# A change to a kernel

A Trainium2 kernel in Tile. Each change is traced through the code before it is run; then its result is given, and at the end why.

## The inputs

From the reference program:

~~~python
kernel_name = 'mk_cond_seq_d1_seqx_r2_82b53c'
~~~

The reference program's inputs, by name, type and shape:

~~~text
x: float32 [32, 128, 512]
cond_1024: float32 [32, 512]
mask_BxS_bk0: bool [32, 128]
L0_cond_ada_w: float32 [512, 1536]
L0_cond_ada_b: float32 [1536]
L0_cond_ssm_w1: float32 [512, 512]
L0_cond_ssm_b1: float32 [512]
L0_cond_ssm_w2: float32 [512, 512]
L0_cond_ssm_b2: float32 [512]
L0_cond_bwd_w1: float32 [512, 512]
L0_cond_bwd_b1: float32 [512]
L0_cond_bwd_w2: float32 [512, 512]
L0_cond_bwd_b2: float32 [512]
L0_cond_ffada_w: float32 [512, 1536]
L0_cond_ffada_b: float32 [1536]
L0_cond_ff_w1: float32 [512, 1024]
L0_cond_ff_b1: float32 [1024]
L0_cond_ff_w2: float32 [1024, 512]
L0_cond_ff_b2: float32 [512]
~~~

## The kernel

This version passes the check below.

~~~python
from contextlib import ExitStack
import concourse.bass as bass
import concourse.tile as tile
from concourse import mybir
from concourse.bass import ts
from concourse.masks import make_identity
from concourse._compat import with_exitstack
F32 = mybir.dt.float32
I32 = mybir.dt.int32
U8 = mybir.dt.uint8
BF16 = mybir.dt.bfloat16
AF = mybir.ActivationFunctionType
ALU = mybir.AluOpType
AX = mybir.AxisListType
EPS = 1e-6
FAR = 8192.0
@with_exitstack
def kernel_body(
    ctx: ExitStack,
    tc: tile.TileContext,
    x: bass.AP,
    cond: bass.AP,
    mask: bass.AP,
    ada_w: bass.AP,
    ada_b: bass.AP,
    ssm_w1: bass.AP,
    ssm_b1: bass.AP,
    ssm_w2: bass.AP,
    ssm_b2: bass.AP,
    bwd_w1: bass.AP,
    bwd_b1: bass.AP,
    bwd_w2: bass.AP,
    bwd_b2: bass.AP,
    ffada_w: bass.AP,
    ffada_b: bass.AP,
    ff_w1: bass.AP,
    ff_b1: bass.AP,
    ff_w2: bass.AP,
    ff_b2: bass.AP,
    out: bass.AP,
):
    nc = tc.nc
    B, S, D = x.shape
    P = 128
    assert S == P
    G = 4
    NG = B // G
    KC = D // P
    FF = ff_w1.shape[1]
    HC = FF // P
    NS = 512
    NH = NS // 2
    NC = NS // P
    assert 2 * D == FF and G * S == 512 and D == 512 and B == 32
    T = B * S
    x_rows = x.rearrange("b s d -> (b s) d")
    out_rows = out.rearrange("b s d -> (b s) d")
    const = ctx.enter_context(tc.tile_pool(name="const", bufs=1))
    xp = ctx.enter_context(tc.tile_pool(name="xp", bufs=2 * G + 2))
    xnp = ctx.enter_context(tc.tile_pool(name="xnp", bufs=G + 2))
    xtp = ctx.enter_context(tc.tile_pool(name="xtp", bufs=2))
    hp = ctx.enter_context(tc.tile_pool(name="hp", bufs=2 * HC))
    tp = ctx.enter_context(tc.tile_pool(name="tp", bufs=4))
    stp = ctx.enter_context(tc.tile_pool(name="stp", bufs=4))
    dram = ctx.enter_context(tc.tile_pool(name="dram", bufs=1, space=bass.MemoryType.DRAM))
    ps_t = ctx.enter_context(tc.tile_pool(name="ps_t", bufs=2, space=bass.MemoryType.PSUM))
    ps_h = ctx.enter_context(tc.tile_pool(name="ps_h", bufs=3, space=bass.MemoryType.PSUM))
    ps_o = ctx.enter_context(tc.tile_pool(name="ps_o", bufs=3, space=bass.MemoryType.PSUM))
    early = ExitStack()
    adap = early.enter_context(tc.tile_pool(name="adap", bufs=KC))
    gsp = early.enter_context(tc.tile_pool(name="gsp", bufs=2))
    mask_u8 = const.tile([B, S], U8, name="mask_u8")
    nc.scalar.dma_start(mask_u8, mask)
    t_sb = tp.tile([B, D], F32, tag="t", name="t_sb")
    nc.sync.dma_start(t_sb, cond)
    def broadcast_rows(t, vec, queue):
        n = vec.shape[0] // D
        each = t.shape[0] // n
        for j in range(n):
            queue.dma_start(
                t[j * each : (j + 1) * each, :],
                vec[ts(j, D)].rearrange("(o d) -> o d", o=1).to_broadcast([each, D]),
            )
    def load_ada(w, which):
        rows = []
        for k in range(KC):
            t = adap.tile([P, 3 * D], F32, tag="ada", name=f"ada_{which}_{k}")
            nc.sync.dma_start(t, w[ts(k, P), :])
            rows.append(t)
        return rows
    modb_a = gsp.tile([3 * B, D], F32, tag="modb", name="modb_a", bufs=1)
    broadcast_rows(modb_a, ada_b, nc.scalar)
    n_bias = 2 * KC + HC
    bias_rows = const.tile([n_bias, P], F32, name="bias_rows")
    at = 0
    col = {}
    for key, vec in (("ssm1", ssm_b1), ("bwd1", bwd_b1), ("ff1", ff_b1)):
        n = vec.shape[0] // P
        nc.scalar.dma_start(bias_rows[at : at + n, :], vec.rearrange("(c p) -> c p", p=P))
        col[key] = at
        at += n
    w1 = const.tile([P, KC, FF], F32, name="w1")
    w2 = const.tile([P, HC, D], F32, name="w2")
    fw1 = const.tile([P, KC, FF], F32, name="fw1")
    fw2 = const.tile([P, HC, D], F32, name="fw2")
    ada_a = load_ada(ada_w, "a")
    for j, w in enumerate((ssm_w1, bwd_w1)):
        nc.sync.dma_start(w1[:, :, ts(j, D)], w.rearrange("(k p) f -> p k f", p=P))
    for j, w in enumerate((ssm_w2, bwd_w2)):
        nc.sync.dma_start(w2[:, ts(j, KC), :], w.rearrange("(k p) f -> p k f", p=P))
    b2 = const.tile([P, D], F32, name="b2")
    b2b = tp.tile([P, D], F32, tag="t", name="b2b")
    fb2 = const.tile([P, D], F32, name="fb2")
    modb_f = gsp.tile([3 * B, D], F32, tag="modb", name="modb_f", bufs=1)
    for t, vec in ((b2, ssm_b2), (b2b, bwd_b2), (modb_f, ffada_b), (fb2, ff_b2)):
        broadcast_rows(t, vec, nc.sync)
    def statistics(src, name):
        n = len(src)
        mv = stp.tile([P, n, 2], F32, tag=f"mv{n}", name=f"mv_{name}")
        for i in range(n):
            st = stp.tile([P, 6], F32, tag="st", name=f"st_{name}_{i}")
            nc.vector.bn_stats(st, src[i])
            nc.vector.bn_aggr(mv[:, i, :], st)
        ve = stp.tile([P, n], F32, tag=f"ve{n}", name=f"ve_{name}")
        nc.vector.tensor_scalar(ve, mv[:, :, 1], EPS, None, ALU.add)
        rstd = stp.tile([P, n], F32, tag=f"rstd{n}", name=f"rstd_{name}")
        nc.gpsimd.tensor_tensor(rstd, ve, half[:, :n], ALU.pow)
        return mv, rstd
    def normalise(src, name):
        mv, rstd = statistics(src, name)
        tiles = []
        for i in range(len(src)):
            t = xnp.tile([P, D], F32, tag="xn", name=f"xn_{name}_{i}")
            nc.vector.tensor_scalar(
                t, src[i], mv[:, i, 0:1], rstd[:, i : i + 1], ALU.subtract, ALU.mult
            )
            tiles.append(t)
        return tiles
    def modulated_slots(src, picked, c, mod, name):
        scale = of_slots(picked, c, mod, 1, ps_o, "o", f"sc_{name}")
        shift = of_slots(picked, c, mod, 0, ps_h, "h", f"sh_{name}")
        mv, rstd = statistics([src], name)
        t = xnp.tile([P, D], F32, tag="xn", name=f"xn_{name}")
        nc.vector.scalar_tensor_tensor(t, src, mv[:, 0, 0:1], scale, ALU.subtract, ALU.mult)
        nc.vector.scalar_tensor_tensor(t, t, rstd, shift, ALU.mult, ALU.add)
        return t
    def transposed_slots(xn, dst, name):
        ptr = ps_t.tile([P, 512], F32, tag="tr", name=f"ptr_{name}")
        for k in range(KC):
            nc.tensor.transpose(ptr[:, ts(k, P)], xn[:, ts(k, P)], ident)
        nc.scalar.copy(dst, ptr.rearrange("p (k s) -> p k s", s=P))
    def hidden(xT, n, w, bcol, func, name):
        h = []
        for f in range(HC):
            ph = ps_h.tile([P, 512], F32, tag="h", name=f"ph_{name}_{f}")
            for k in range(KC):
                nc.tensor.matmul(
                    ph[:, :n], w[:, k, ts(f, P)], xT[:, k, :], start=(k == 0), stop=(k == KC - 1)
                )
            t = hp.tile([P, G * S], F32, tag="h", name=f"h_{name}_{f}")
            nc.scalar.activation(
                t[:, :n], ph[:, :n], func, bias=biasT[:, bcol + f : bcol + f + 1]
            )
            h.append(t)
        return h
    def project(i, h, w, bias, gate, name):
        po = ps_o.tile([P, 512], F32, tag="o", name=f"po_{name}_{i}")
        for f in range(HC):
            nc.tensor.matmul(po, h[f][:, ts(i, P)], w[:, f, :], start=(f == 0), stop=(f == HC - 1))
        t = tp.tile([P, D], F32, tag="t", name=f"t_{name}_{i}")
        nc.vector.tensor_tensor(t, po, bias, ALU.add)
        nc.vector.tensor_tensor(t, t, gate, ALU.mult)
        return t
    def pick_slots(h):
        part = ts(h, NH)
        nc.vector.tensor_scalar(inside[:, part], slot_row[:, part], behind, None, ALU.is_lt)
        nc.vector.scalar_tensor_tensor(
            pick[:, part], slot_row[:, part], first, inside[:, part], ALU.is_ge, ALU.mult
        )
    def tokens_of(picked, slots, n, name):
        pl = ps_t.tile([P, 512], F32, tag="tr", name=f"pl_{name}")
        for c in range(n):
            nc.tensor.matmul(pl[:, ts(c, S)], picked[:B, ts(c, P)], rank, start=True, stop=True)
        view = pl[:, : n * S].rearrange("p (c s) -> p c s", s=S)
        before = stp.tile([P, n, S - 1], F32, tag=f"before{n}", name=f"before_{name}", bufs=1)
        nc.vector.tensor_tensor(
            before,
            view[:, :, : S - 1],
            slots.unsqueeze(2).to_broadcast([P, n, S - 1]),
            ALU.is_le,
        )
        token = stp.tile([P, n], F32, tag=f"token{n}", name=f"token_{name}", bufs=1)
        nc.vector.tensor_reduce(token, before, axis=AX.X, op=ALU.add)
        token_i = const.tile([P, n], I32, name=f"token_i_{name}")
        nc.vector.tensor_tensor(token_i, token, view[:, :, S - 1], ALU.add)
        return token_i
    def gather(dst, token_col):
        nc.gpsimd.indirect_dma_start(
            out=dst,
            out_offset=None,
            in_=x_rows,
            in_offset=bass.IndirectOffsetOnAxis(ap=token_col, axis=0),
        )
    xc = []
    def find_slots(h):
        part = slice(h * NC // 2, (h + 1) * NC // 2)
        return tokens_of(pick[:, ts(h, NH)], slot_col[:, part], NC // 2, f"s{h}")
    def gather_slots(token_i):
        for c in range(NC // 2):
            t = xp.tile([P, D], F32, tag="x", name=f"xc_{len(xc)}")
            gather(t, token_i[:, c : c + 1])
            xc.append(t)
    def modulation(rows, modb, which):
        nc.vector.tensor_scalar(modb[B : 2 * B], modb[B : 2 * B], 1.0, None, ALU.add)
        pm = ps_o.tile([P, 512], F32, tag="o", name=f"pm_{which}")
        for k in range(KC):
            for j in range(3):
                nc.tensor.matmul(
                    pm[ts(j, B), :],
                    sT[:, k, :],
                    rows[k][:, ts(j, D)],
                    start=(k == 0),
                    stop=(k == KC - 1),
                )
        mod = const.tile([3 * B, D], F32, name=f"mod_{which}")
        nc.vector.tensor_tensor(mod, pm[: 3 * B, :], modb, ALU.add)
        return mod
    def of_slots(picked, c, mod, j, pool, tag, name):
        t = pool.tile([P, 512], F32, tag=tag, name=name)
        nc.tensor.matmul(
            t, picked[ts(j, B), ts(c, P)], mod[ts(j, B), :], start=True, stop=True
        )
        return t
    gates = {}
    def prepared(h):
        xT = xtp.tile([P, KC, NS], F32, tag="xT", name=f"xT_s{h}")[:, :, :NH]
        for c in range(NC // 2):
            at = h * (NC // 2) + c
            t = modulated_slots(xc[at], pick, at, mod1, f"s{at}")
            gate = of_slots(pick, at, mod1, 2, ps_o, "o", f"gate_s{at}")
            transposed_slots(t, xT[:, :, ts(c, P)], f"s{at}")
            gates[at] = gsp.tile([P, D], F32, tag="gs", name=f"gs_{at}")
            nc.scalar.copy(gates[at], gate)
        return xT
    def finish_slots(h, h1):
        for c in range(NC // 2):
            at = h * (NC // 2) + c
            t = project(c, h1, w2, b2, gates[at], f"s{at}")
            nc.vector.tensor_tensor(t, t, xc[at], ALU.add)
            nc.sync.dma_start(x1_rows[ts(at, P), :], t)
    biasT = const.tile([P, n_bias], F32, name="biasT")
    x1_rows = dram.tile([NS, D], F32, name="x1_rows")
    opening = ExitStack()
    opening.enter_context(
        tc.manual_schedule(
            engines={
                mybir.EngineType.PE,
                mybir.EngineType.DVE,
                mybir.EngineType.Activation,
                mybir.EngineType.Pool,
            }
        )
    )
    ident = const.tile([P, P], F32, name="ident")
    make_identity(nc, ident)
    upper = const.tile([B, 2, 4, B], BF16, name="upper")
    nc.vector.memset(upper, 1.0)
    for j, op in enumerate((ALU.is_gt, ALU.is_ge)):
        nc.gpsimd.affine_select(
            out=upper[:, j],
            in_=upper[:, j],
            compare_op=op,
            fill=0.0,
            base=0,
            pattern=[[0, 4], [1, B]],
            channel_multiplier=-1,
        )
    lower = const.tile([P, P], BF16, name="lower")
    nc.vector.memset(lower, 1.0)
    nc.gpsimd.affine_select(
        out=lower,
        in_=lower,
        compare_op=ALU.is_ge,
        fill=0.0,
        base=0,
        pattern=[[1, P]],
        channel_multiplier=-1,
    )
    slot_row = const.tile([P, NS], F32, name="slot_row")
    nc.gpsimd.iota(
        slot_row,
        pattern=[[1, NS]],
        base=0,
        channel_multiplier=0,
        allow_small_or_imprecise_dtypes=True,
    )
    slot_col = const.tile([P, NC], F32, name="slot_col")
    nc.gpsimd.iota(
        slot_col,
        pattern=[[P, NC]],
        base=0,
        channel_multiplier=1,
        allow_small_or_imprecise_dtypes=True,
    )
    rank = const.tile([B, S], F32, name="rank")
    nc.gpsimd.iota(
        rank[:, S - 1 : S],
        pattern=[[0, 1]],
        base=0,
        channel_multiplier=S,
        allow_small_or_imprecise_dtypes=True,
    )
    half = const.tile([P, G], F32, name="half")
    nc.vector.memset(half, -0.5)
    mask_f = const.tile([B, S], F32, name="mask_f")
    nc.vector.tensor_copy(mask_f, mask_u8)
    count = const.tile([B, 1], BF16, name="count")
    with nc.allow_low_precision(reason="whole numbers up to 128"):
        nc.vector.tensor_reduce(count, mask_f, axis=AX.X, op=ALU.add)
    pb = ps_t.tile([P, 512], F32, tag="tr", name="pb")
    nc.tensor.transpose(pb[:, :B], mask_f, ident[:B, :B])
    for j in range(2):
        nc.tensor.matmul(
            pb[:, B + j : B + j + 1],
            upper[:, j].rearrange("p c b -> p (c b)"),
            count,
            start=True,
            stop=True,
        )
    edges = const.tile([P, 2], F32, name="edges")
    nc.vector.tensor_copy(edges, pb[:, B : B + 2])
    first, behind = (edges[:, j : j + 1] for j in range(2))
    maskT = const.tile([P, B], BF16, name="maskT")
    nc.vector.tensor_copy(maskT, pb[:, :B])
    pg = ps_t.tile([P, 512], F32, tag="tr", name="pg")
    nc.tensor.matmul(pg[:B, :S], maskT, lower, start=True, stop=True)
    inside = tp.tile([P, NS], F32, tag="t", name="inside")
    pick = const.tile([P, NS], F32, name="pick")
    pick_slots(0)
    nc.vector.tensor_scalar(rank[:, : S - 1], pg[:B, : S - 1], first[:B], None, ALU.add)
    token_i = find_slots(0)
    s_sb = tp.tile([B, D], F32, tag="t", name="s_sb")
    nc.scalar.activation(s_sb, t_sb, AF.Silu)
    warm = stp.tile([1, 1], F32, tag="warm", name="warm", bufs=1)
    nc.scalar.activation(warm, s_sb[0:1, 0:1], AF.Gelu)
    sT = const.tile([P, KC, B], F32, name="sT")
    ptr = ps_t.tile([P, 512], F32, tag="tr", name="ptr_s")
    for k in range(KC):
        nc.tensor.transpose(ptr[:, ts(k, B)], s_sb[:, ts(k, P)], ident[:B, :B])
    nc.scalar.copy(sT.rearrange("p k b -> p (k b)"), ptr[:, : KC * B])
    gather_slots(token_i)
    pick_slots(1)
    every = const.tile([B, 2, P], BF16, name="every")
    nc.vector.memset(every, 1.0)
    nc.gpsimd.affine_select(
        out=every[:, 1],
        in_=every[:, 1],
        compare_op=ALU.is_gt,
        fill=0.0,
        base=2 * G,
        pattern=[[0, P]],
        channel_multiplier=-1,
    )
    mod1 = modulation(ada_a, modb_a, "a")
    xT_s = prepared(0)
    token_i = find_slots(1)
    gather_slots(token_i)
    ptr = ps_t.tile([P, 512], F32, tag="tr", name="ptr_b")
    nc.tensor.transpose(ptr[:, :n_bias], bias_rows, ident[:n_bias, :n_bias])
    nc.scalar.copy(biasT, ptr[:, :n_bias])
    h1 = hidden(xT_s, NH, w1, col["ssm1"], AF.Gelu, "s0")
    xT_s = prepared(1)
    nc.vector.tensor_tensor(b2, b2, b2b, ALU.add)
    finish_slots(0, h1)
    slot_of = const.tile([B, S], F32, name="slot_of")
    nc.vector.tensor_scalar(slot_of, pg[:B, :S], first[:B], -1.0 - FAR, ALU.add, ALU.add)
    nc.vector.tensor_tensor(slot_of, slot_of, mask_f, ALU.mult)
    nc.vector.tensor_scalar(slot_of, slot_of, FAR, None, ALU.add)
    pp = ps_t.tile([P, 512], F32, tag="tr", name="pp")
    nc.tensor.transpose(pp[:, :B], slot_of, ident[:B, :B])
    slot_i = const.tile([P, B], I32, name="slot_i")
    nc.vector.tensor_copy(slot_i, pp[:, :B])
    ffada_f = load_ada(ffada_w, "f")
    nc.sync.dma_start(fw1, ff_w1.rearrange("(k p) f -> p k f", p=P))
    nc.sync.dma_start(fw2, ff_w2.rearrange("(k p) f -> p k f", p=P))
    mod2 = modulation(ffada_f, modb_f, "f")
    modT = const.tile([P, KC, 3 * B], F32, name="modT")
    ptr = ps_t.tile([P, 512], F32, tag="tr", name="ptr_mod")
    for k in range(KC):
        nc.tensor.transpose(
            ptr[:, ts(k, 3 * B)], mod2[:, ts(k, P)], ident[: 3 * B, : 3 * B]
        )
    nc.vector.tensor_copy(modT.rearrange("p k c -> p (k c)"), ptr[:, : KC * 3 * B])
    gate_rows = dram.tile([B, D], F32, name="gate_rows")
    nc.gpsimd.dma_start(gate_rows, mod2[2 * B : 3 * B, :])
    pt = ps_t.tile([P, 512], F32, tag="tr", name="pt")
    for j in range(2):
        nc.tensor.matmul(pt[:, j : j + 1], every[:, j], count, start=True, stop=True)
    totals = const.tile([P, 2], F32, name="totals")
    nc.vector.tensor_copy(totals, pt[:, :2])
    total = totals[:, 0:1]
    start_at = const.tile([P, 1], F32, name="start_at")
    nc.vector.tensor_scalar(
        start_at, totals[:, 1:2], float(NH), -float(NS - NH), ALU.is_gt, ALU.mult
    )
    nc.vector.tensor_scalar(start_at, start_at, float(NS), None, ALU.add)
    more_f = const.tile([P, 1], F32, name="more_f")
    nc.vector.tensor_tensor(more_f, total, start_at, ALU.subtract)
    nc.vector.tensor_scalar(more_f, more_f, float(P - 1), 0.0, ALU.add, ALU.max)
    more_i = const.tile([P, 1], I32, name="more_i")
    nc.vector.tensor_copy(more_i, more_f)
    nc.vector.tensor_scalar(more_i, more_i, 7, None, ALU.logical_shift_right)
    row_l = const.tile([P, P], F32, name="row_l")
    nc.vector.tensor_scalar(row_l, slot_row[:, :P], start_at, None, ALU.add)
    col_l = const.tile([P, 1], F32, name="col_l")
    nc.vector.tensor_scalar(col_l, slot_col[:, 0:1], start_at, None, ALU.add)
    early.close()
    gp = ctx.enter_context(tc.tile_pool(name="gp", bufs=2))
    def load_x(g):
        tiles = []
        for i in range(G):
            b = g * G + i
            t = xp.tile([P, D], F32, tag="x", name=f"x_{g}_{i}")
            nc.sync.dma_start(t, x[b])
            tiles.append(t)
        return tiles
    def take_first_half(g, tiles):
        slots = NH if g < 2 else NS
        for i in range(G):
            b = g * G + i
            nc.gpsimd.indirect_dma_start(
                out=tiles[i],
                out_offset=None,
                in_=x1_rows[:slots, :],
                in_offset=bass.IndirectOffsetOnAxis(ap=slot_i[:, b : b + 1], axis=0),
                bounds_check=slots - 1,
                oob_is_err=False,
            )
    def transposed(g, xn):
        xT = xtp.tile([P, KC, G * S], F32, tag="xT", name=f"xT_{g}")
        for k in range(KC):
            ptr = ps_t.tile([P, 512], F32, tag="tr", name=f"ptr_{g}_{k}")
            for i in range(G):
                nc.tensor.transpose(ptr[:, ts(i, P)], xn[i][:, ts(k, P)], ident)
            for i in range(G):
                b = g * G + i
                nc.scalar.activation(
                    xT[:, k, ts(i, P)],
                    ptr[:, ts(i, P)],
                    AF.Identity,
                    bias=modT[:, k, b : b + 1],
                    scale=modT[:, k, B + b : B + b + 1],
                )
        return xT
    def gate_tiles(g):
        t = gp.tile([P, G, D], F32, tag="gate", name=f"gate_{g}")
        nc.gpsimd.dma_start(
            t, gate_rows[g * G : (g + 1) * G, :].unsqueeze(0).to_broadcast([P, G, D])
        )
        return t
    xt = load_x(0)
    take_first_half(0, xt)
    h1 = hidden(xT_s, NH, w1, col["ssm1"], AF.Gelu, "s1")
    xT = transposed(0, normalise(xt, "0"))
    finish_slots(1, h1)
    opening.close()
    for g in range(NG):
        if g + 1 < NG:
            xt_next = load_x(g + 1)
            take_first_half(g + 1, xt_next)
        gate = gate_tiles(g)
        h2 = hidden(xT, G * S, fw1, col["ff1"], AF.Gelu_apprx_tanh, f"f{g}")
        if g + 1 < NG:
            xT = transposed(g + 1, normalise(xt_next, f"{g + 1}"))
        for i in range(G):
            t = project(i, h2, fw2, fb2, gate[:, i, :], f"f{g}")
            nc.vector.tensor_tensor(xt[i], xt[i], t, ALU.add)
            nc.sync.dma_start(out[g * G + i], xt[i])
        if g + 1 < NG:
            xt = xt_next
    more = nc.values_load(
        more_i[0:1, 0:1],
        min_val=0,
        max_val=(T - NH) // P,
        skip_runtime_bounds_check_because="it is (the masked tokens - start + 127) / 128, at least 0",
    )
    with tc.For_i(0, more, 1):
        in_l = stp.tile([P, P], F32, tag="in_l", name="in_l", bufs=1)
        nc.vector.tensor_scalar(in_l, row_l, behind, None, ALU.is_lt)
        pick_l = stp.tile([P, P], F32, tag="pick_l", name="pick_l", bufs=1)
        nc.vector.scalar_tensor_tensor(pick_l, row_l, first, in_l, ALU.is_ge, ALU.mult)
        tok_i = tokens_of(pick_l, col_l, 1, "l")
        none = stp.tile([P, 1], F32, tag="none", name="none", bufs=1)
        nc.vector.tensor_scalar(none, col_l, total, FAR, ALU.is_ge, ALU.mult)
        to_i = stp.tile([P, 1], I32, tag="to_i", name="to_i", bufs=1)
        nc.vector.tensor_tensor(to_i, none, tok_i, ALU.add)
        xl = xp.tile([P, D], F32, tag="x", name="xl")
        gather(xl, tok_i)
        for half_no, (mod, wa, wb, bias, bcol, func) in enumerate(
            (
                (mod1, w1, w2, b2, col["ssm1"], AF.Gelu),
                (mod2, fw1, fw2, fb2, col["ff1"], AF.Gelu_apprx_tanh),
            )
        ):
            xn_l = modulated_slots(xl, pick_l, 0, mod, f"l{half_no}")
            xT_l = xtp.tile([P, KC, P], F32, tag="xTl", name=f"xT_l{half_no}", bufs=1)
            transposed_slots(xn_l, xT_l, f"l{half_no}")
            h_l = hidden(xT_l, P, wa, bcol, func, f"l{half_no}")
            gate_l = of_slots(pick_l, 0, mod, 2, ps_h, "h", f"gate_l{half_no}")
            t = project(0, h_l, wb, bias, gate_l, f"l{half_no}")
            nc.vector.tensor_tensor(xl, xl, t, ALU.add)
        nc.gpsimd.indirect_dma_start(
            out=out_rows,
            out_offset=bass.IndirectOffsetOnAxis(ap=to_i, axis=0),
            in_=xl,
            in_offset=None,
            bounds_check=T - 1,
            oob_is_err=False,
        )
        nc.vector.tensor_scalar(row_l, row_l, float(P), None, ALU.add)
        nc.vector.tensor_scalar(col_l, col_l, float(P), None, ALU.add)
_INS = [
    "x",
    "cond_1024",
    "mask_BxS_bk0",
    "L0_cond_ada_w",
    "L0_cond_ada_b",
    "L0_cond_ssm_w1",
    "L0_cond_ssm_b1",
    "L0_cond_ssm_w2",
    "L0_cond_ssm_b2",
    "L0_cond_bwd_w1",
    "L0_cond_bwd_b1",
    "L0_cond_bwd_w2",
    "L0_cond_bwd_b2",
    "L0_cond_ffada_w",
    "L0_cond_ffada_b",
    "L0_cond_ff_w1",
    "L0_cond_ff_b1",
    "L0_cond_ff_w2",
    "L0_cond_ff_b2",
]
_OUTS = [((32, 128, 512), "float32")]
def kernel(**inputs):
    import numpy as _np
    import concourse.bacc as _bacc
    import concourse.tile as _tile
    from concourse import mybir as _mybir
    from concourse.bass_utils import run_bass_kernel_spmd as _run
    nc = _bacc.Bacc("TRN2", target_bir_lowering=False, num_devices=1)
    arrays, args = {}, []
    for name in _INS:
        a = _np.ascontiguousarray(inputs[name])
        arrays[f"in_{name}_dram"] = a
        args.append(nc.dram_tensor(f"in_{name}_dram", a.shape, _mybir.dt.from_np(a.dtype), kind="ExternalInput").ap())
    for i, (shape, dtype) in enumerate(_OUTS):
        dt = _mybir.dt.from_np(_np.dtype(dtype))
        args.append(nc.dram_tensor(f"out_{i}_dram", shape, dt, kind="ExternalOutput").ap())
    with _tile.TileContext(nc) as tc:
        kernel_body(tc, *args)
    r = _run(nc, [arrays], core_ids=[0])
    got = tuple(r.results[0][f"out_{i}_dram"] for i in range(len(_OUTS)))
    return got[0]
~~~

## The check

Each version is built for the chip and then run in the instruction-level simulator with its race detector on. The run must end, and the outputs must be finite and agree with the reference within bounds. A version can fail by a data race, a semaphore race, a deadlock, NaN or inf, wrong values, a read of memory that it has not written, or a refusal by the build. The simulator fills memory that was never written with NaN and refuses most reads of bytes that still belong to an earlier tile. Tile gives a tile its slot at its first write; tiles of one tag take their slots in the order in which the code first writes them, while other ready work may be reordered; a deadlock over slots is found when the kernel is built.

## Change 1, to the kernel above

~~~diff
--- before.py
+++ after.py
@@ -67,7 +67,7 @@
     ps_h = ctx.enter_context(tc.tile_pool(name="ps_h", bufs=3, space=bass.MemoryType.PSUM))
     ps_o = ctx.enter_context(tc.tile_pool(name="ps_o", bufs=3, space=bass.MemoryType.PSUM))
     early = ExitStack()
-    adap = early.enter_context(tc.tile_pool(name="adap", bufs=KC))
+    adap = early.enter_context(tc.tile_pool(name="adap", bufs=1))
     gsp = early.enter_context(tc.tile_pool(name="gsp", bufs=2))
     mask_u8 = const.tile([B, S], U8, name="mask_u8")
     nc.scalar.dma_start(mask_u8, mask)
@@ -81,39 +81,28 @@
                 t[j * each : (j + 1) * each, :],
                 vec[ts(j, D)].rearrange("(o d) -> o d", o=1).to_broadcast([each, D]),
             )
-    def load_ada(w, which):
-        rows = []
+    def load_ada(w, which, split):
+        t = adap.tile([P, KC, 3 * D], F32, tag="ada", name=f"ada_{which}")
         for k in range(KC):
-            t = adap.tile([P, 3 * D], F32, tag="ada", name=f"ada_{which}_{k}")
-            nc.sync.dma_start(t, w[ts(k, P), :])
-            rows.append(t)
-        return rows
+            nc.sync.dma_start(t[:, k, :split], w[ts(k, P), :split])
+        if split < 3 * D:
+            nc.sync.dma_start(
+                t[:, :, split:], w[:, split:].rearrange("(k p) d -> p k d", p=P)
+            )
+        return t
     modb_a = gsp.tile([3 * B, D], F32, tag="modb", name="modb_a", bufs=1)
-    broadcast_rows(modb_a, ada_b, nc.scalar)
     n_bias = 2 * KC + HC
     bias_rows = const.tile([n_bias, P], F32, name="bias_rows")
-    at = 0
-    col = {}
-    for key, vec in (("ssm1", ssm_b1), ("bwd1", bwd_b1), ("ff1", ff_b1)):
-        n = vec.shape[0] // P
-        nc.scalar.dma_start(bias_rows[at : at + n, :], vec.rearrange("(c p) -> c p", p=P))
-        col[key] = at
-        at += n
+    col = {"ssm1": 0, "bwd1": KC, "ff1": 2 * KC}
     w1 = const.tile([P, KC, FF], F32, name="w1")
     w2 = const.tile([P, HC, D], F32, name="w2")
     fw1 = const.tile([P, KC, FF], F32, name="fw1")
     fw2 = const.tile([P, HC, D], F32, name="fw2")
-    ada_a = load_ada(ada_w, "a")
+    ada_a = load_ada(ada_w, "a", 2 * D)
     for j, w in enumerate((ssm_w1, bwd_w1)):
         nc.sync.dma_start(w1[:, :, ts(j, D)], w.rearrange("(k p) f -> p k f", p=P))
     for j, w in enumerate((ssm_w2, bwd_w2)):
         nc.sync.dma_start(w2[:, ts(j, KC), :], w.rearrange("(k p) f -> p k f", p=P))
-    b2 = const.tile([P, D], F32, name="b2")
-    b2b = tp.tile([P, D], F32, tag="t", name="b2b")
-    fb2 = const.tile([P, D], F32, name="fb2")
-    modb_f = gsp.tile([3 * B, D], F32, tag="modb", name="modb_f", bufs=1)
-    for t, vec in ((b2, ssm_b2), (b2b, bwd_b2), (modb_f, ffada_b), (fb2, ff_b2)):
-        broadcast_rows(t, vec, nc.sync)
     def statistics(src, name):
         n = len(src)
         mv = stp.tile([P, n, 2], F32, tag=f"mv{n}", name=f"mv_{name}")
@@ -136,9 +125,7 @@
             )
             tiles.append(t)
         return tiles
-    def modulated_slots(src, picked, c, mod, name):
-        scale = of_slots(picked, c, mod, 1, ps_o, "o", f"sc_{name}")
-        shift = of_slots(picked, c, mod, 0, ps_h, "h", f"sh_{name}")
+    def modulated(src, scale, shift, name):
         mv, rstd = statistics([src], name)
         t = xnp.tile([P, D], F32, tag="xn", name=f"xn_{name}")
         nc.vector.scalar_tensor_tensor(t, src, mv[:, 0, 0:1], scale, ALU.subtract, ALU.mult)
@@ -149,9 +136,9 @@
         for k in range(KC):
             nc.tensor.transpose(ptr[:, ts(k, P)], xn[:, ts(k, P)], ident)
         nc.scalar.copy(dst, ptr.rearrange("p (k s) -> p k s", s=P))
-    def hidden(xT, n, w, bcol, func, name):
+    def hidden(xT, n, w, bcol, func, name, parts=range(HC)):
         h = []
-        for f in range(HC):
+        for f in parts:
             ph = ps_h.tile([P, 512], F32, tag="h", name=f"ph_{name}_{f}")
             for k in range(KC):
                 nc.tensor.matmul(
@@ -210,44 +197,34 @@
             t = xp.tile([P, D], F32, tag="x", name=f"xc_{len(xc)}")
             gather(t, token_i[:, c : c + 1])
             xc.append(t)
-    def modulation(rows, modb, which):
-        nc.vector.tensor_scalar(modb[B : 2 * B], modb[B : 2 * B], 1.0, None, ALU.add)
-        pm = ps_o.tile([P, 512], F32, tag="o", name=f"pm_{which}")
+    def modulation(pm, mod, ada, modb, lo, hi):
         for k in range(KC):
-            for j in range(3):
+            for j in range(lo, hi):
                 nc.tensor.matmul(
                     pm[ts(j, B), :],
                     sT[:, k, :],
-                    rows[k][:, ts(j, D)],
+                    ada[:, k, ts(j, D)],
                     start=(k == 0),
                     stop=(k == KC - 1),
                 )
-        mod = const.tile([3 * B, D], F32, name=f"mod_{which}")
-        nc.vector.tensor_tensor(mod, pm[: 3 * B, :], modb, ALU.add)
-        return mod
+        rows = slice(lo * B, hi * B)
+        nc.vector.tensor_tensor(mod[rows], pm[rows], modb[rows], ALU.add)
     def of_slots(picked, c, mod, j, pool, tag, name):
         t = pool.tile([P, 512], F32, tag=tag, name=name)
         nc.tensor.matmul(
             t, picked[ts(j, B), ts(c, P)], mod[ts(j, B), :], start=True, stop=True
         )
         return t
-    gates = {}
-    def prepared(h):
-        xT = xtp.tile([P, KC, NS], F32, tag="xT", name=f"xT_s{h}")[:, :, :NH]
-        for c in range(NC // 2):
-            at = h * (NC // 2) + c
-            t = modulated_slots(xc[at], pick, at, mod1, f"s{at}")
-            gate = of_slots(pick, at, mod1, 2, ps_o, "o", f"gate_s{at}")
-            transposed_slots(t, xT[:, :, ts(c, P)], f"s{at}")
-            gates[at] = gsp.tile([P, D], F32, tag="gs", name=f"gs_{at}")
-            nc.scalar.copy(gates[at], gate)
-        return xT
-    def finish_slots(h, h1):
-        for c in range(NC // 2):
-            at = h * (NC // 2) + c
-            t = project(c, h1, w2, b2, gates[at], f"s{at}")
-            nc.vector.tensor_tensor(t, t, xc[at], ALU.add)
-            nc.sync.dma_start(x1_rows[ts(at, P), :], t)
+    def slot_part(at, j, pool, tag):
+        return of_slots(pick, at, mod1, j, pool, tag, f"part{j}_s{at}")
+    def keep_gate(at, gate):
+        t = gsp.tile([P, D], F32, tag="gs", name=f"gs_{at}")
+        nc.scalar.copy(t, gate)
+        return t
+    def finish_slots(at, h1, gate):
+        t = project(at % (NC // 2), h1, w2, b2, gate, f"s{at}")
+        nc.vector.tensor_tensor(t, t, xc[at], ALU.add)
+        nc.sync.dma_start(x1_rows[ts(at, P), :], t)
     biasT = const.tile([P, n_bias], F32, name="biasT")
     x1_rows = dram.tile([NS, D], F32, name="x1_rows")
     opening = ExitStack()
@@ -338,18 +315,48 @@
     pick = const.tile([P, NS], F32, name="pick")
     pick_slots(0)
     nc.vector.tensor_scalar(rank[:, : S - 1], pg[:B, : S - 1], first[:B], None, ALU.add)
-    token_i = find_slots(0)
     s_sb = tp.tile([B, D], F32, tag="t", name="s_sb")
     nc.scalar.activation(s_sb, t_sb, AF.Silu)
-    warm = stp.tile([1, 1], F32, tag="warm", name="warm", bufs=1)
-    nc.scalar.activation(warm, s_sb[0:1, 0:1], AF.Gelu)
     sT = const.tile([P, KC, B], F32, name="sT")
-    ptr = ps_t.tile([P, 512], F32, tag="tr", name="ptr_s")
+    ptr = ps_o.tile([P, 512], F32, tag="o", name="ptr_s")
     for k in range(KC):
         nc.tensor.transpose(ptr[:, ts(k, B)], s_sb[:, ts(k, P)], ident[:B, :B])
     nc.scalar.copy(sT.rearrange("p k b -> p (k b)"), ptr[:, : KC * B])
+    broadcast_rows(modb_a, ada_b, nc.scalar)
+    for key, vec in (("ssm1", ssm_b1), ("bwd1", bwd_b1), ("ff1", ff_b1)):
+        n = vec.shape[0] // P
+        nc.scalar.dma_start(
+            bias_rows[col[key] : col[key] + n, :], vec.rearrange("(c p) -> c p", p=P)
+        )
+    warm = stp.tile([1, 1], F32, tag="warm", name="warm", bufs=1)
+    nc.scalar.activation(warm, s_sb[0:1, 0:1], AF.Gelu)
+    token_i = find_slots(0)
     gather_slots(token_i)
     pick_slots(1)
+    slot_of = const.tile([B, S], F32, name="slot_of")
+    nc.vector.tensor_scalar(slot_of, pg[:B, :S], first[:B], -1.0 - FAR, ALU.add, ALU.add)
+    nc.vector.tensor_tensor(slot_of, slot_of, mask_f, ALU.mult)
+    nc.vector.tensor_scalar(slot_of, slot_of, FAR, None, ALU.add)
+    mod1 = const.tile([3 * B, D], F32, name="mod1")
+    nc.vector.tensor_scalar(modb_a[B : 2 * B], modb_a[B : 2 * B], 1.0, None, ALU.add)
+    pm = ps_o.tile([P, 512], F32, tag="o", name="pm_ss")
+    modulation(pm, mod1, ada_a, modb_a, 0, 2)
+    rows = [(slot_part(c, 1, ps_o, "o"), slot_part(c, 0, ps_h, "h")) for c in range(2)]
+    pm = ps_o.tile([P, 512], F32, tag="o", name="pm_g")
+    xT_s = xtp.tile([P, KC, NS], F32, tag="xT", name="xT_s0")[:, :, :NH]
+    xT_t = xtp.tile([P, KC, NS], F32, tag="xT", name="xT_s1")[:, :, :NH]
+    xn_s = [modulated(xc[0], *rows[0], "s0")]
+    xn_s.append(modulated(xc[1], *rows[1], "s1"))
+    modulation(pm, mod1, ada_a, modb_a, 2, 3)
+    ada_f = load_ada(ffada_w, "f", 3 * D)
+    b2 = const.tile([P, D], F32, name="b2")
+    b2b = tp.tile([P, D], F32, tag="t", name="b2b")
+    fb2 = const.tile([P, D], F32, name="fb2")
+    modb_f = gsp.tile([3 * B, D], F32, tag="modb", name="modb_f", bufs=1)
+    for t, vec in ((b2, ssm_b2), (b2b, bwd_b2), (modb_f, ffada_b), (fb2, ff_b2)):
+        broadcast_rows(t, vec, nc.sync)
+    nc.sync.dma_start(fw1, ff_w1.rearrange("(k p) f -> p k f", p=P))
+    nc.sync.dma_start(fw2, ff_w2.rearrange("(k p) f -> p k f", p=P))
     every = const.tile([B, 2, P], BF16, name="every")
     nc.vector.memset(every, 1.0)
     nc.gpsimd.affine_select(
@@ -361,29 +368,38 @@
         pattern=[[0, P]],
         channel_multiplier=-1,
     )
-    mod1 = modulation(ada_a, modb_a, "a")
-    xT_s = prepared(0)
+    transposed_slots(xn_s[0], xT_s[:, :, ts(0, P)], "s0")
     token_i = find_slots(1)
     gather_slots(token_i)
+    transposed_slots(xn_s[1], xT_s[:, :, ts(1, P)], "s1")
     ptr = ps_t.tile([P, 512], F32, tag="tr", name="ptr_b")
     nc.tensor.transpose(ptr[:, :n_bias], bias_rows, ident[:n_bias, :n_bias])
+    nc.tensor.transpose(ptr[:, n_bias : n_bias + B], slot_of, ident[:B, :B])
     nc.scalar.copy(biasT, ptr[:, :n_bias])
-    h1 = hidden(xT_s, NH, w1, col["ssm1"], AF.Gelu, "s0")
-    xT_s = prepared(1)
+    slot_i = const.tile([P, B], I32, name="slot_i")
+    nc.vector.tensor_copy(slot_i, ptr[:, n_bias : n_bias + B])
+    h1 = []
+    gs = []
+    xn_s = []
+    for c in range(2):
+        h1 += hidden(xT_s, NH, w1, 0, AF.Gelu, "s0", range(4 * c, 4 * c + 3))
+        rows = slot_part(2 + c, 1, ps_o, "o"), slot_part(2 + c, 0, ps_o, "o")
+        gs.append(keep_gate(c, slot_part(c, 2, ps_o, "o")))
+        xn_s.append(modulated(xc[2 + c], *rows, f"s{2 + c}"))
+        h1 += hidden(xT_s, NH, w1, 0, AF.Gelu, "s0", range(4 * c + 3, 4 * c + 4))
+        if c == 1:
+            transposed_slots(xn_s[0], xT_t[:, :, ts(0, P)], "s2")
     nc.vector.tensor_tensor(b2, b2, b2b, ALU.add)
-    finish_slots(0, h1)
-    slot_of = const.tile([B, S], F32, name="slot_of")
-    nc.vector.tensor_scalar(slot_of, pg[:B, :S], first[:B], -1.0 - FAR, ALU.add, ALU.add)
-    nc.vector.tensor_tensor(slot_of, slot_of, mask_f, ALU.mult)
-    nc.vector.tensor_scalar(slot_of, slot_of, FAR, None, ALU.add)
-    pp = ps_t.tile([P, 512], F32, tag="tr", name="pp")
-    nc.tensor.transpose(pp[:, :B], slot_of, ident[:B, :B])
-    slot_i = const.tile([P, B], I32, name="slot_i")
-    nc.vector.tensor_copy(slot_i, pp[:, :B])
-    ffada_f = load_ada(ffada_w, "f")
-    nc.sync.dma_start(fw1, ff_w1.rearrange("(k p) f -> p k f", p=P))
-    nc.sync.dma_start(fw2, ff_w2.rearrange("(k p) f -> p k f", p=P))
-    mod2 = modulation(ffada_f, modb_f, "f")
+    finish_slots(0, h1, gs[0])
+    transposed_slots(xn_s[1], xT_t[:, :, ts(1, P)], "s3")
+    mod2 = const.tile([3 * B, D], F32, name="mod2")
+    nc.vector.tensor_scalar(modb_f[B : 2 * B], modb_f[B : 2 * B], 1.0, None, ALU.add)
+    pm = ps_o.tile([P, 512], F32, tag="o", name="pm_f")
+    modulation(pm, mod2, ada_f, modb_f, 0, 3)
+    gate_rows = dram.tile([B, D], F32, name="gate_rows")
+    nc.gpsimd.dma_start(gate_rows, mod2[2 * B : 3 * B, :])
+    finish_slots(1, h1, gs[1])
+    gs = [keep_gate(c, slot_part(c, 2, ps_o, "o")) for c in (2, 3)]
     modT = const.tile([P, KC, 3 * B], F32, name="modT")
     ptr = ps_t.tile([P, 512], F32, tag="tr", name="ptr_mod")
     for k in range(KC):
@@ -391,8 +407,6 @@
             ptr[:, ts(k, 3 * B)], mod2[:, ts(k, P)], ident[: 3 * B, : 3 * B]
         )
     nc.vector.tensor_copy(modT.rearrange("p k c -> p (k c)"), ptr[:, : KC * 3 * B])
-    gate_rows = dram.tile([B, D], F32, name="gate_rows")
-    nc.gpsimd.dma_start(gate_rows, mod2[2 * B : 3 * B, :])
     pt = ps_t.tile([P, 512], F32, tag="tr", name="pt")
     for j in range(2):
         nc.tensor.matmul(pt[:, j : j + 1], every[:, j], count, start=True, stop=True)
@@ -436,9 +450,8 @@
                 bounds_check=slots - 1,
                 oob_is_err=False,
             )
-    def transposed(g, xn):
-        xT = xtp.tile([P, KC, G * S], F32, tag="xT", name=f"xT_{g}")
-        for k in range(KC):
+    def transposed(g, xn, xT, blocks):
+        for k in blocks:
             ptr = ps_t.tile([P, 512], F32, tag="tr", name=f"ptr_{g}_{k}")
             for i in range(G):
                 nc.tensor.transpose(ptr[:, ts(i, P)], xn[i][:, ts(k, P)], ident)
@@ -451,7 +464,6 @@
                     bias=modT[:, k, b : b + 1],
                     scale=modT[:, k, B + b : B + b + 1],
                 )
-        return xT
     def gate_tiles(g):
         t = gp.tile([P, G, D], F32, tag="gate", name=f"gate_{g}")
         nc.gpsimd.dma_start(
@@ -460,9 +472,13 @@
         return t
     xt = load_x(0)
     take_first_half(0, xt)
-    h1 = hidden(xT_s, NH, w1, col["ssm1"], AF.Gelu, "s1")
-    xT = transposed(0, normalise(xt, "0"))
-    finish_slots(1, h1)
+    h1 = hidden(xT_t, NH, w1, 0, AF.Gelu, "s1")
+    xn = normalise(xt, "0")
+    xT = xtp.tile([P, KC, G * S], F32, tag="xT", name="xT_0")
+    transposed(0, xn, xT, range(2))
+    finish_slots(2, h1, gs[0])
+    transposed(0, xn, xT, range(2, KC))
+    finish_slots(3, h1, gs[1])
     opening.close()
     for g in range(NG):
         if g + 1 < NG:
@@ -471,7 +487,8 @@
         gate = gate_tiles(g)
         h2 = hidden(xT, G * S, fw1, col["ff1"], AF.Gelu_apprx_tanh, f"f{g}")
         if g + 1 < NG:
-            xT = transposed(g + 1, normalise(xt_next, f"{g + 1}"))
+            xT = xtp.tile([P, KC, G * S], F32, tag="xT", name=f"xT_{g + 1}")
+            transposed(g + 1, normalise(xt_next, f"{g + 1}"), xT, range(KC))
         for i in range(G):
             t = project(i, h2, fw2, fb2, gate[:, i, :], f"f{g}")
             nc.vector.tensor_tensor(xt[i], xt[i], t, ALU.add)
@@ -502,7 +519,9 @@
                 (mod2, fw1, fw2, fb2, col["ff1"], AF.Gelu_apprx_tanh),
             )
         ):
-            xn_l = modulated_slots(xl, pick_l, 0, mod, f"l{half_no}")
+            scale = of_slots(pick_l, 0, mod, 1, ps_o, "o", f"sc_l{half_no}")
+            shift = of_slots(pick_l, 0, mod, 0, ps_h, "h", f"sh_l{half_no}")
+            xn_l = modulated(xl, scale, shift, f"l{half_no}")
             xT_l = xtp.tile([P, KC, P], F32, tag="xTl", name=f"xT_l{half_no}", bufs=1)
             transposed_slots(xn_l, xT_l, f"l{half_no}")
             h_l = hidden(xT_l, P, wa, bcol, func, f"l{half_no}")
~~~

### Trace

1. Hunks in order.
- `adap` to bufs=1; `load_ada` fills one [128, 4, 1536] tile, split by columns.
- The `modb_a` and `bias_rows` DMAs move into the `manual_schedule` block; `col` becomes constant; `b2`, `b2b`, `fb2`, `modb_f` move later.
- `modulated` takes scale and shift; `hidden` takes `parts`; `modulation` writes rows lo*B..hi*B of given `pm`, `mod`.
- `slot_part`, `keep_gate` (tag gs, 2 slots), per-chunk `finish_slots`.
- `ptr_s` moves to tag o; `slot_of` moves up; mod1 in two parts; `ada_f`, `fw1`, `fw2` loads earlier.
- `slot_of` transposed into `ptr_b`; `hidden` interleaved with slot parts; mod2 and `gate_rows` earlier.
- `transposed` takes `xT` and `blocks`; the For_i body forms scale and shift itself.

2. Loads. `col`: ssm1 has 512/128 = 4 rows at 0, bwd1 4 rows at 4, ff1 8 rows at 8, as before; `bcol` 0 equals `col["ssm1"]`. "a": four DMAs fill `t[:, k, :1024]`, one fills `t[:, :, 1024:]`, with the "(k p)" rearrange on the DRAM side. "f": split 1536, four whole rows. The tile is 4*1536*4 = 24576 bytes, the same as four slots of 6144. Both xT tiles of the opening fit the 2 existing slots; no growth.

3. `ada_f` needs the single ada slot. Last reader of `ada_a`: the j=2 matmuls into `pm_g`, written in code just before `load_ada(ffada_w, ...)`. Those need `sT`, the `ada_a` DMA and an o slot. None depends on a sync DMA issued after `ada_f`, so the wait ends.

4. `modb_f` (bufs=1) waits for the add `mod[64:96] = pm[64:96] + modb[64:96]`, which precedes it. Behind it on sync: `fb2`, `fw1`, `fw2`, then the `x1_rows` stores; none feeds that add. The `+1` on `modb_a[32:64]` follows `broadcast_rows(modb_a, ...)` and precedes the first `modulation`; likewise for `modb_f`.

5. Tag t, 4 slots, first writes: `t_sb`, `inside`, `s_sb`, `b2b`, `t_s0`, `t_s1`, ... `t_sb` is free after Silu, `s_sb` after its transposes and the Gelu warm, `inside` after `pick_slots(1)`; `b2b` after `b2 + b2b`, which precedes `finish_slots(0, ...)`. At most `b2b` plus one t tile are live later.

6. Tag o, 3 slots, in order: `ptr_s` (freed by the ACT copy to `sT`), `pm_ss`, part1_s0, part1_s1, `pm_g`. part1_s1 is fourth and takes `ptr_s`'s slot. `pm_g` is fifth: its first matmul follows, and `pm_ss` was freed by the DVE add that part1_s0 already needed. Loop c=0: part1_s2, part0_s2, part2_s0: needs part1_s0, part1_s1 (freed by both `modulated` calls) and `pm_g` (freed by its add), all earlier on DVE. c=1: part1_s3, part0_s3, part2_s1 reuse slots freed by `modulated` s2 and `keep_gate(0)`. Does `modulated` s2 depend on later PE work? It needs `xc[2]` from `find_slots(1)`, issued earlier, and Pool's pow, after the gathers. No cycle. Then `po_s0`, `pm_f`, `po_s1`, part2_s2, part2_s3, `po_s1_0`, `po_s1_1` each find an earlier reader.

7. `pm` groups. For lo=0, hi=2, j=0 writes partitions 0-31, j=1 32-63, each with `start=(k == 0)`. The Trainium skill, PSUM — Partial Sum Buffer, states that a first matmul clears bits per bank and 32-partition quadrant written, so the groups are independent. `pm_g` writes partitions 64-95 and is read only as `pm[64:96]`; `pm_ss` only as `pm[0:64]`. No unwritten PSUM row is read. The add at rows 64-95 has `mod`, `pm`, `modb` all starting at 64, one PSUM input, one SBUF input. Part j=2 of mod1 is first read by `slot_part(0, 2, ...)`, after that add.

8. Tag h PSUM, 3 slots: part0_s0, part0_s1, then `ph` tiles. The shifts are freed by `modulated` s0, s1, which come before `hidden` needs `xT_s`. SBUF tag h, 16 slots: c=0 gives f 0,1,2 then 3; c=1 gives 4,5,6 then 7; `h1` holds f in order 0..7. The s1 set makes 16; the s0 set is freed after `finish_slots(1)`.

9. Tag tr, 2 slots: `pb`, `pg`, `pl_s0`, `ptr_s0`, `pl_s1`, `ptr_s1`, `ptr_b`, ... `pg` stays live until `slot_of` is formed, now before `ptr_s0`; `pl_s0` takes `pb`'s slot after the `edges` and `maskT` copies. `pl_s1` needs `pl_s0` or `pg` freed, both by earlier DVE work. `ptr_s1` needs `ptr_s0` copied by ACT. The chain unwinds in code order.

10. `ptr_b`: columns 0-15 from `bias_rows` [16,128], columns 16-47 from `slot_of` [32,128]; both are 128-partition fp32 outputs. The second transpose clears bits only; columns 0-15 keep data and nothing accumulates. ACT reads `ptr[:, :16]`, DVE reads `ptr[:, 16:48]`: two engines, one bank, all quadrants. The same page of the Trainium skill warns that ScalarE and VectorE reads of one bank and quadrant collide even on disjoint columns. Is there an order? Both accesses are in one Tile tile, outside any `tile_critical`; Tile serialises same-bank accesses of two engines within a tensor and emits the semaphore. The `manual_schedule` line names engines whose order is fixed. The copy to `biasT` precedes the DVE copy in code, so the added edge points forward and forms no cycle.

11. Tag gs, 2 slots: gs_0, gs_1, then gs_2, gs_3 after `finish_slots(1)`. gs_0 is freed in `finish_slots(0)` by the DVE gate multiply; the ACT copy for gs_2 waits on DVE work already issued. `finish_slots(2, h1, gs[0])` uses chunk 2 % 2 = 0 of the s1 hidden set, `xc[2]`, rows 256-383; at=3 uses chunk 1, rows 384-511. `gs` is rebound to chunks 2, 3 before that. `early.close()` precedes these reads in code, as it did for `gates[2]`, `gates[3]`; `gp` opens over released space and its first write, `gate_0`, comes in the main loop, after both `finish_slots`, under Tile's release dependency.

12. Tag xT, 2 slots: `xT_s0`, `xT_s1`, `xT_0`. `xT_0` waits for `hidden` s0's last matmul, long done; `xT_1` waits for `hidden` s1. `xT_t` chunks 0 and 1 are written (s2, s3) before `hidden(xT_t, ...)`. `xT_0` blocks 0-1 and 2-3 are both written before the main loop. `take_first_half(0)` reads `x1_rows[:256]`, stored by `finish_slots` 0 and 1; g=1 also 256; g=2 reads 512, after chunks 2, 3. Tag xn, 6 slots: s0..s3 transposed before the four of `normalise`. Tag x, 10 slots: four xc plus four; `x_1_*` wait for xc tiles freed in the opening.

13. ACT queue: Silu, `sT` copy, six DMAs, Gelu warm. `bias_rows` is read at `ptr_b`, later; `mod2` is complete before `gate_rows` and `modT`. The For_i body is the same work as before.

14. No certain fault appears. Slot chains resolve in code order and each new read has an earlier writer. The riskiest new access is the ACT and DVE pair on `ptr_b`, closed by both using the single tile `ptr = ps_t.tile(..., name="ptr_b")`, whose bank Tile serialises. The forecast is a pass, with a bank conflict there as the remaining risk.

Verdict before the run: it passes the check (chance of passing: 73 in 100).

### Result

The version passed the check. It also gave the right result on a Trainium2 chip.

## Why change 1 passed

A near version deadlocked:

~~~text
DeadlockException: Deadlock detected!
Tile ada_f_113 (needed by I-114, InstDMACopy from kernel.py::87) is waiting for a slot of tag 'ada' of pool 'adap' (bufs=1); all of that tag's slots are held by ada_a_103.
Tile modb_a_97 (needed by I-182, InstDMACopy from kernel.py::80) is waiting for a slot of tag 'modb' of pool 'gsp' (bufs=1); all of that tag's slots are held by modb_f_121.
If the tiles on a line above must be live at the same time, raise bufs= for their tag or give some of them another tag.
  line 578, in kernel: with _tile.TileContext(nc) as tc:
~~~

From that version to this one:

~~~diff
--- before.py
+++ after.py
@@ -104,13 +104,4 @@
     for j, w in enumerate((ssm_w2, bwd_w2)):
         nc.sync.dma_start(w2[:, ts(j, KC), :], w.rearrange("(k p) f -> p k f", p=P))
-    ada_f = load_ada(ffada_w, "f", 3 * D)
-    b2 = const.tile([P, D], F32, name="b2")
-    b2b = tp.tile([P, D], F32, tag="t", name="b2b")
-    fb2 = const.tile([P, D], F32, name="fb2")
-    modb_f = gsp.tile([3 * B, D], F32, tag="modb", name="modb_f", bufs=1)
-    for t, vec in ((b2, ssm_b2), (b2b, bwd_b2), (modb_f, ffada_b), (fb2, ff_b2)):
-        broadcast_rows(t, vec, nc.sync)
-    nc.sync.dma_start(fw1, ff_w1.rearrange("(k p) f -> p k f", p=P))
-    nc.sync.dma_start(fw2, ff_w2.rearrange("(k p) f -> p k f", p=P))
     def statistics(src, name):
         n = len(src)
@@ -358,4 +349,13 @@
     xn_s.append(modulated(xc[1], *rows[1], "s1"))
     modulation(pm, mod1, ada_a, modb_a, 2, 3)
+    ada_f = load_ada(ffada_w, "f", 3 * D)
+    b2 = const.tile([P, D], F32, name="b2")
+    b2b = tp.tile([P, D], F32, tag="t", name="b2b")
+    fb2 = const.tile([P, D], F32, name="fb2")
+    modb_f = gsp.tile([3 * B, D], F32, tag="modb", name="modb_f", bufs=1)
+    for t, vec in ((b2, ssm_b2), (b2b, bwd_b2), (modb_f, ffada_b), (fb2, ff_b2)):
+        broadcast_rows(t, vec, nc.sync)
+    nc.sync.dma_start(fw1, ff_w1.rearrange("(k p) f -> p k f", p=P))
+    nc.sync.dma_start(fw2, ff_w2.rearrange("(k p) f -> p k f", p=P))
     every = const.tile([B, 2, P], BF16, name="every")
     nc.vector.memset(every, 1.0)
~~~

The tight place is the pair of single-slot tags: `ada` (`bufs=1` after this change) and `modb`. The deciding rule comes from the check's statement and the message, not a skill page: a tile takes its slot at its first write, and tiles of one tag are first written in code order.

The change moves `broadcast_rows(modb_a, ada_b, nc.scalar)` into the opening block, so the `tile()` call of `modb_a` at the top reserves nothing. The version holds because the loads of `ada_f` and `modb_f` stand after `modulation(pm, mod1, ada_a, modb_a, 2, 3)`, the last reader of both `ada_a` and `modb_a`.

The near version has that block above `def statistics`. There `modb_f_121` is written first and holds the slot, and `modb_a_97` (I-182) waits. `modb_f` is released by the add that forms `mod2`, which needs matmuls on `ada_f_113`. That tile (I-114) waits for `ada_a_103`, whose last matmuls write `pm_g`. In tag `o`, `pm_g` follows the first `slot_part` tiles, which read `mod1`, which needs `modb_a`. The message names the two waits; the links between them are read from the code. The build gave no program, so nothing reached a chip.

The original kernel also loaded `modb_f` early; there the broadcast into `modb_a` preceded it in the code.

The trace in hindsight. Steps 3 and 4 decided it, though neither said that the moved `modb_a` broadcast must stay ahead of `modb_f`'s.

Step 5, "At most `b2b` plus one t tile are live later": false; a `project` tile lives until its `x1_rows` store ends, so two can overlap. Step 6, "`po_s1_0`, `po_s1_1`" for the last pair: these come from `at` = 2 and 3, with `i` = 0 and 1. Step 12, "`x_1_*` wait": 10 − 8 leaves two slots, so at most two of four wait on xc tiles.

Step 10 rested on Tile serialising the bank of a single tile, step 11 on `early.close()` behaviour; the race-detector pass and chip result settle both for these runs. Step 14 ranked `ptr_b` riskiest; the near version points to slot order.

To carry over. When a change moves the first write of a tile whose tag has one slot, list that tag's first writes in code order, not its `tile()` calls. Then check that the last reader of the earlier holder needs nothing from a tile waiting on it, through other single-slot tags included.
